# A change to a kernel

A Trainium2 kernel in raw Bass for eight cores. Each change is traced through the code before it is run; then its result is given, and at the end why.

## The inputs

The reference program's inputs, by name, type and shape, before any split over the cores:

~~~text
x: float32 [32, 128, 128]
ctx_1024: float32 [32, 120, 128]
itok_BxS2_0_2047: int32 [32, 120]
mask_SxS2_ik1: int32 [128, 120]
mask_1x1xSxS2_ik0: int32 [1, 1, 128, 120]
L0_xattn_Wq: float32 [128, 128]
L0_xattn_bq: float32 [128]
L0_xattn_Wk: float32 [128, 128]
L0_xattn_bk: float32 [128]
L0_xattn_Wv: float32 [128, 128]
L0_xattn_bv: float32 [128]
L0_xattn_Wp: float32 [128, 128]
L0_xattn_bp: float32 [128]
L0_ffn_fast_b: float32 [16, 16]
L0_ffn_w_fc: float32 [512, 128]
L0_ffn_w_proj: float32 [128, 512]
L0_ffn_u: float32 [512, 16]
L0_ffn_v: float32 [16, 128]
L0_ffn_gate: float32 []
L1_xattn_Wq: float32 [128, 128]
L1_xattn_Wk: float32 [128, 128]
L1_xattn_Wv: float32 [128, 128]
L1_ffn_Wg: float32 [128, 8]
L1_ffn_gamma: float32 [8, 128]
L1_ffn_beta: float32 [8, 128]
L1_ffn_W1: float32 [8, 128, 512]
L1_ffn_b1: float32 [8, 512]
L1_ffn_W2: float32 [8, 512, 128]
L1_ffn_b2: float32 [8, 128]
L2_xattn_Wq: float32 [8, 8]
L2_xattn_Wk: float32 [8, 8]
L2_xattn_Wv: float32 [8, 8]
L2_xattn_Wo: float32 [128, 128]
L2_xattn_bo: float32 [128]
L2_ffn_norm_g: float32 [128]
L2_ffn_norm_b: float32 [128]
L2_ffn_slot_g: float32 [128]
L2_ffn_slot_b: float32 [128]
L2_ffn_scale: float32 [1]
L2_ffn_slot_embeds: float32 [16, 64, 128]
L2_ffn_Wg: float32 [16, 128, 256]
L2_ffn_bg: float32 [16, 256]
L2_ffn_Wu: float32 [16, 128, 256]
L2_ffn_bu: float32 [16, 256]
L2_ffn_Wd: float32 [16, 256, 128]
L2_ffn_bd: float32 [16, 128]
L3_xattn_Wq: float32 [128, 128]
L3_xattn_bq: float32 [128]
L3_xattn_Wk: float32 [128, 128]
L3_xattn_bk: float32 [128]
L3_xattn_Wv: float32 [128, 128]
L3_xattn_bv: float32 [128]
L3_xattn_Wo: float32 [128, 128]
L3_xattn_bo: float32 [128]
L3_ffn_scale: float32 [128]
L3_ffn_centroids: float32 [8, 128]
L3_ffn_up_w: float32 [8, 128, 512]
L3_ffn_down_w: float32 [8, 256, 128]
~~~

## The kernel

This version passes the check below. Parts that the changes do not touch are left out, as marked.

~~~python
from contextlib import ExitStack
import numpy as np
import concourse.bass as bass
from concourse import mybir
F32 = mybir.dt.float32
BF16 = mybir.dt.bfloat16
F16 = mybir.dt.float16
I32 = mybir.dt.int32
ALU = mybir.AluOpType
ACT = mybir.ActivationFunctionType
AX = mybir.AxisListType
NCORES = 8
# ... lines 13 to 15 left out
T = NB * N
H, HD = 16, 8
E1, F1 = 8, 512
E2, SL2, F2 = 16, 64, 256
NS = E2 * SL2
E3, F3 = 8, 256
# ... lines 22 to 25 left out
BLK = 32
# ... lines 27 to 38 left out
EARLY, N_EARLY = columns(wk0=D, wv0=D, wq0=D, wp0=D, idn=128, bd=D)
KEEP, N_KEEP = columns(rank=E1, selh=H, sel=E1, v1=D, wg1=E1, gamma=E1, beta=E1, b2=E1, b1=4 * E1, norm_g=1,
                       norm_b=1, slot_g=1, slot_b=1, scale3=1, bd=E2, cent=E3, bgu=4 * E2, bq3=1, bk3=1)
MID, N_MID = columns(fc=F0, pj=F0, q1=D, k1=D, o2=D, slots=NS // 128 * D)
LATE, N_LATE = columns(q3=D, k3=D, v3=D, o3=D)
TINY, N_TINY = columns(fbt=R0, v=D, ut=F0, q8=HD, k8=HD, v8=HD, e8=D)
ROWS = ("L0_xattn_bq", "L0_xattn_bk", "L0_xattn_bv", "L0_xattn_bp", "L2_xattn_bo", "L3_xattn_bv", "L3_xattn_bo")
PER = {}
def per(stage, **counts):
    for name, n in counts.items():
        PER[f"{stage}_{name}"] = n
# ... lines 50 to 61 left out
per("m3", xx=1, xpt=3, ds_ps=1, top=7, oh_ps=1, oht=1, mk_ps=E3, xm=E3, up_ps=2 * E3,
    silu=2 * E3, sg=2 * E3, hm=2 * E3, high=2 * E3, low=2 * E3, dn_ps=2 * E3, yt=1, y_ps=1, out=1, stored=1)
RUN = dict(a2=dict(at=0), a3=dict(at=1), m1=dict(mn=0, my=0), m2=dict(mn=1), m3=dict(mn=2, my=1))
CHUNK, PIECE = 2048, 512
# ... lines 66 to 77 stand in the diff
    first = sum(n for step, n in counts.items() if step < (e, c))
    return range(min(first, PIECES), min(first + counts.get((e, c), 0), PIECES))
M3LAG = 3
# ... lines 81 to 85 left out
M3N = 11 + 4 * E3 + 2 * M3LAG + 1
def turn(stage):
    def v(name, k):
        return PER[name] * RUN.get(stage, {}).get(name[:2], 0) + k
    return v
def build(nc, t, out):
    ctx = ExitStack()
    with ctx:
# ... lines 94 to 97 left out
        sem = semaphores("", PER)
        loaded = semaphores("loaded_", ("x", "ct", "early", "rows", "c", "keep", "mid", "tiny", "mask", "late", "select",
                                        "w1", "w2", "bounce0", "bounce1"))
        made = semaphores("made_by_", PREP)
        chain = semaphores("chain_", ("vector", "pool"))
        def by(name):
            return made[next(engine for engine, names in PREP.items() if name in names)]
        def ready(name, k=1):
            engine, names = next((engine, names) for engine, names in PREP.items() if name in names)
            return made[engine], [n for n, x in enumerate(names, 1) if x == name][k - 1]
        W1 = sb("W1", [D, E1, F1])
# ... lines 109 to 116 left out
        SET = sb("SET", [D, NS])
# ... lines 118 to 122 left out
        EAR = sb("EAR", [128, N_EARLY])
# ... lines 124 to 133 left out
        def vec(name, k=0, n=1):
            at, _ = KEEP[name]
            return KEP[:, at + k:at + k + n]
# ... lines 137 to 139 left out
        IDN = early("idn")
# ... lines 141 to 147 left out
        CSQ = sb("CSQ", [D, E3])
        SGB = sb("SGB", [D, 2])
        IDB = sb("IDB", [128, 128], BF16)
        ONE = sb("ONE", [128, 128])
# ... lines 152 to 167 left out
        AQT = sb("AQT", [128, NB, D])
# ... lines 169 to 181 left out
        def aa(at, n, *shape):
            return part(AA, at, n, shape)
        QK = aa(0, 1024, 2, NB, D)
        VV = aa(1024, NB * (D + 1), NB, D + 1)
        KVM = aa(1600, NB * 144, NB, 144)
        QKM = aa(2240, 128)
        QKS = aa(2368, 128)
# ... lines 189 to 194 stand in the diff
        PTT = aa(3584, 512, NB, N)
        V1 = aa(4096, 512, NB, D)
        SQT = aa(2048, 512, NB, N)
        NM1 = aa(4608, NB)
        SM1 = aa(4616, NB)
        RM1 = aa(4624, NB)
        MH = sb("MH", [128, NB, D])
        MHT = sb("MHT", [128, NB, D])
        CWT = sb("CWT", [2 * E1, T], F16)
# ... lines 204 to 211 left out
        YT = aa(0, 512)
        ACC = ma(6656, 512, NB, N)
        SLS = ma(0, 4096).bitcast(F16).rearrange("p (e a n) -> p e a n", e=E2, a=2)
# ... lines 215 to 272 left out
        def tiny(name, rows=R0):
            at, n = TINY[name]
            return TIN[0:rows, at:at + n]
        ABS = SET[:, :].rearrange("p (a f) -> p a f", a=2)
# ... lines 277 to 289 left out
        def bank(k, lo=0, hi=512, rows=128):
            return PS[0:rows, k, lo:hi]
# ... lines 292 to 298 left out
        def _(pool):
# ... lines 300 to 311 left out
            pool.memset(VV[:, :, D:D + 1], 1.0).then_inc(by("ones"), 1)
            a1 = turn("a1")
            pool.wait_ge(*ready("ones"))
            rstd(a1, "a1", 0)
            pool.wait_ge(loaded["rows"], 16)
# ... lines 317 to 319 left out
            def split(stage, src):
                high, low = (VA[stage][:, :, :, at:at + HD].rearrange("p b h d -> p (b h) d") for at in (0, HD + 1))
                src = src.rearrange("p b (h d) -> p (b h) d", h=H)
                made = f"va{stage[1]}"
                pool.tensor_copy(high, src).then_inc(by(made), 1)
                pool.wait_ge(*ready(made, 1))
                pool.tensor_tensor(low, src, high, ALU.subtract).then_inc(by(made), 1)
            pool.wait_ge(loaded["ct"], 16)
            pool.wait_ge(*ready("k2h"))
            pool.tensor_tensor(KHL["a2"][:, 1, :], CT[:, :, :].rearrange("p b n -> p (b n)"), KHL["a2"][:, 0, :],
                               ALU.subtract).then_inc(by("k2l"), 1)
            pool.wait_ge(loaded["c"], 16)
            split("a2", C[:, :, :])
            own = [0]
            def step(ins):
# ... lines 335 to 340 stand in the diff
            step(pool.tensor_tensor(half, half, w, ALU.subtract))
            step(pool.tensor_tensor(half, half, w, ALU.add))
            pool.tensor_tensor(WPJ[:, :, :].rearrange("p c d -> p (c d)"), half, scale, ALU.mult).then_inc(by("wpj"), 1)
            rstd(a1, "a1", 1)
            pool.wait_ge(*ready("slot_mv"))
            pool.tensor_tensor(SRS, SRS, EXPO[:, :], ALU.pow).then_inc(by("slot_rs"), 1)
            pool.wait_ge(*ready("slot_rs"))
            for k in range(8):
                last = pool.tensor_scalar(SE[:, k, :], SE[:, k, :], SMV[:, k, 0:1], SRS[:, k:k + 1], ALU.subtract, ALU.mult)
            last.then_inc(by("slot_xn"), 1)
            rstd(a1, "a1", 2)
            pool.wait_ge(loaded["w1"], 16)
            pool.wait_ge(loaded["keep"], 16)
            def gain(k):
                for e in range(E1 // 2 * k, E1 // 2 * k + E1 // 2):
                    last = pool.tensor_scalar(W1G[:, e % (E1 // 2), :], W1[:, e, :], vec("gamma", e), WS, ALU.mult, ALU.mult)
                last.then_inc(by("w1g"), 1)
# ... lines 358 to 360 left out
            def attention(stage, bias):
                v = turn(stage)
# ... lines 363 to 366 left out
                for u in range(UNITS - LAST):
# ... lines 368 to 370 left out
                    pool.tensor_tensor(ETL[u % 3][0:S2], ET[u % 2][0:S2], ETH[u % 3][0:S2], ALU.subtract).then_inc(sem["at_etl"], 1)
# ... lines 372 to 380 left out
            def m2():
                v = turn("m2")
                rstd(v, "mn")
                for s in range(M2N):
# ... lines 385 to 391 left out
                    if j == 0 and 0 <= k < 8:
                        pool.wait_ge(sem["m2_high"], v("m2_high", k + 1))
                        dst = SLS[:, 2 * k:2 * k + 2, :, :]
                        pool.tensor_tensor(dst[:, :, 1, :], SLT[k % 2], dst[:, :, 0, :], ALU.subtract).then_inc(sem["m2_low"], 1)
                    e, j = divmod(s - M2E, 3)
                    n = 2 * e + j - 1
                    if j < 2 and 0 <= n < 2 * E2:
                        pool.wait_ge(sem["m2_high"], v("m2_high", 8 + n + 1))
                        dst = HTS[n // 2 % 2][:, n % 2, :, :]
                        pool.tensor_tensor(dst[:, 1, :], HT[n // 2 % 2][:, n % 2, :], dst[:, 0, :], ALU.subtract).then_inc(sem["m2_low"], 1)
            def m3():
                v = turn("m3")
                rstd(v, "mn")
                for s in range(M3N):
# ... lines 406 to 410 left out
                    if j == 0 and 0 <= n < 2 * E3:
                        pool.wait_ge(sem["m3_high"], v("m3_high", n + 1))
                        pool.tensor_tensor(HMS[n % 4][:, 1, :], HM[n % 2], HMS[n % 4][:, 0, :], ALU.subtract).then_inc(sem["m3_low"], 1)
# ... lines 414 to 419 left out
        def _(act):
            def copy(dst, src, name):
                act.activation(dst, src, ACT.Copy).then_inc(sem[name], 1)
            def wait(name, k=1):
                act.wait_ge(sem["a1_" + name], k)
            act.dma_start(CT[:, :, :], t["ct"]).then_inc(loaded["ct"], 16)
            act.wait_ge(loaded["ct"], 16)
            act.activation(KHL["a2"][:, 0, :], CT[:, :, :].rearrange("p b n -> p (b n)"), ACT.Copy).then_inc(by("k2h"), 1)
# ... lines 428 to 432 left out
            act.wait_ge(*ready("ones"))
            act.wait_ge(*ready("tiny_ps"))
            act.activation(FBV, bank(6, 0, D, R0), ACT.Copy).then_inc(by("fbv"), 1)
            act.activation(A8X, bank(6, 128, 128 + HD, HD), ACT.Copy).then_inc(by("a8x"), 1)
            act.wait_ge(loaded["mid"], 16)
            act.activation(ABS.rearrange("p a f -> p (a f)"), RAW[:, 0:2 * F0], ACT.Abs).then_inc(by("abs"), 1)
            wait("q", 3)
            act.activation(QK[:, 0, :, :], QK[:, 0, :, :], ACT.Exp).then_inc(sem["a1_exp"], 1)
            act.wait_ge(*ready("a1w_ps"))
            act.activation(A1[:, :], bank(7, 0, 128), ACT.Copy).then_inc(by("a1w"), 1)
            act.wait_ge(*ready("scales"))
            act.activation(HALF[:, 0, :], SCL[0], ACT.Copy, scale=0.5)
            act.activation(HALF[:, 1, :], SCL[1], ACT.Copy, scale=0.5).then_inc(by("half"), 1)
            wait("qt_ps")
            copy(AQT[:, :, :], bank4(2), "a1_qt")
            act.wait_ge(*ready("o2_ps"))
            act.activation(W2O[:, :], bank(6, 384, 512), ACT.Copy).then_inc(by("o2"), 1)
            wait("ot_ps")
            copy(ANT[:, :, :], bank4(2), "a1_ot")
# ... lines 452 to 457 stand in the diff
                wait("h_ps", c + 1)
                if c >= 2:
                    wait("sq", c - 1)
                act.activation(R1[:, c % 2, :], bank((1, 2, 3, 0)[c]), ACT.Relu).then_inc(sem["a1_relu"], 1)
            def keys(stage, k):
                made = f"ke{stage[1]}"
                act.wait_ge(*ready(made + "_ps", k + 1))
                act.activation(KE[stage][:, k, :], bank(KEY_BANKS[stage][k], 0, NB * S2), ACT.Copy).then_inc(by(made), 1)
            for k in range(NK):
                keys("a2", k)
            def high(k):
                act.wait_ge(*ready("beta_ps"))
                act.wait_ge(*ready("w1g", k + 1))
                act.activation(W1S[:, E1 // 2 * k:E1 // 2 * k + E1 // 2, 0:F1], W1G, ACT.Copy).then_inc(by("w1h"), 1)
# ... lines 472 to 476 left out
            act.activation(AQT[:, :, :], bank4(1), ACT.Copy, scale=float(D) ** -0.5).then_inc(sem["a1_t_sb"], 1)
# ... lines 478 to 487 left out
            for k in range(2):
                act.wait_ge(*ready("set_ps", k + 1))
                act.activation(SET[:, 512 * k:512 * k + 512], bank(5 + k), ACT.Identity, bias=SGB[:, 1:2],
                               scale=SGB[:, 0:1]).then_inc(by("set"), 1)
            def attention(stage):
# ... lines 493 to 498 left out
                act.activation(QHL[:, 0, :], bank(1), ACT.Identity, bias=0.0 if stage == "a2" else vec("bq3")).then_inc(sem["at_qh"], 1)
# ... lines 500 to 529 left out
            def m1():
                v = turn("m1")
                for s in range(M1N):
# ... lines 533 to 537 left out
                    if s >= 11:
# ... lines 539 to 550 left out
                        for p in pieces(e, c):
                            chunk = p // (CHUNK // PIECE)
                            act.wait_ge(loaded[f"bounce{chunk % 2}"], 16 * (chunk // 2 + 1))
                            src, high_half, _ = piece(p)
                            act.activation(high_half, src, ACT.Copy, scale=WS).then_inc(by("wh"), 1)
# ... lines 556 to 567 left out
            def m2():
# ... lines 569 to 571 left out
                for s in range(M2N):
                    if s == 0:
                        act.wait_ge(sem["mn_xh_ps"], v("mn_xh_ps", 1))
                        act.activation(MHT[:, :, :], bank4(0), ACT.Identity, bias=vec("norm_b"),
                                       scale=vec("norm_g")).then_inc(sem["m2_xpt"], 1)
                    e, j = divmod(s - M2E, 3)
                    n = 2 * e + j - 1
                    if j < 2 and 0 <= n < 2 * E2:
# ... lines 580 to 582 left out
                        act.activation(HTS[n // 2 % 2][:, n % 2, 0, :], HT[n // 2 % 2][:, n % 2, :], ACT.Copy).then_inc(sem["m2_high"], 1)
                    if 0 <= e < E2 and j < 2:
# ... lines 585 to 587 left out
                        act.activation(GL[e % 2][:, j, :], bank(GU[e % 2][j], 0, 256), ACT.Gelu, scale=1.0 / WS,
                                       bias=vec("bgu", 2 * e + j)).then_inc(sem["m2_gelu"], 1)
# ... lines 590 to 635 left out
            def m3():
                v = turn("m3")
                OHT = CWT.bitcast(BF16)
                for s in range(M3N):
                    if s == 4:
                        act.wait_ge(sem["mn_xh_ps"], v("mn_xh_ps", 1))
                        act.activation(MHT[:, :, :], bank4(1), ACT.Copy, scale=vec("scale3")).then_inc(sem["m3_xpt"], 1)
                        act.activation(SQT[:, :, :], bank4(1), ACT.Square, scale=vec("scale3")).then_inc(sem["m3_xpt"], 1)
                        act.activation(MHS[:, 0, :], bank(1), ACT.Copy, scale=vec("scale3")).then_inc(sem["m3_xpt"], 1)
# ... lines 645 to 656 left out
                    if j == 0 and 0 <= n < 2 * E3:
# ... lines 658 to 660 left out
                        act.activation(HMS[n % 4][:, 0, :], HM[n % 2], ACT.Copy).then_inc(sem["m3_high"], 1)
                    if s == M3N - 3:
                        act.wait_ge(sem["m3_dn_ps"], v("m3_dn_ps", 2 * E3))
                        act.activation(YT3[:, :, :], bank4(4), ACT.Copy, scale=0.5 * WS ** -2).then_inc(sem["m3_yt"], 1)
# ... lines 665 to 670 left out
        def _(dve):
            own = [0]
            def step(ins):
                own[0] += 1
                ins.then_inc(chain["vector"], 1)
                dve.wait_ge(chain["vector"], own[0])
# ... lines 677 to 695 left out
            def low(k):
                dve.wait_ge(*ready("w1h", k + 1))
                half = slice(E1 // 2 * k, E1 // 2 * k + E1 // 2)
                dve.tensor_tensor(W1S[:, half, F1:2 * F1], W1G, W1S[:, half, 0:F1], ALU.subtract).then_inc(by("w1l"), 1)
            def a1():
# ... lines 701 to 704 left out
                dve.wait_ge(loaded["x"], 16)
                stats(v, "a1", 0, x)
                norm(v, "a1", 0, x)
                dve.wait_ge(loaded["rows"], 16)
# ... lines 709 to 712 left out
                dve.tensor_tensor(kq, bank4(3, 128, S2), BC[0:S2, BK0, :].unsqueeze(1).to_broadcast([S2, NB, D]),
                                  ALU.add).then_inc(sem["a1_k"], 1)
                after("k", 1)
                step(dve.tensor_reduce(high, heads, AX.X, ALU.max))
                dve.tensor_tensor(heads, heads, high.unsqueeze(2).to_broadcast([S2, 64, HD]), ALU.subtract).then_inc(sem["a1_k"], 1)
                after("kv_ps", 2)
                dve.wait_ge(*ready("ones"))
# ... lines 720 to 724 left out
                dve.tensor_tensor(q, bank4(2), BC[:, BQ0, :].unsqueeze(1).to_broadcast([128, NB, D]), ALU.add).then_inc(sem["a1_q"], 1)
                after("q", 1)
                dve.tensor_reduce(QKM[:, 0:64], qheads, AX.X, ALU.max).then_inc(sem["a1_q"], 1)
                after("q", 2)
                dve.tensor_tensor(qheads, qheads, QKM[:, 0:64].unsqueeze(2).to_broadcast([128, 64, HD]),
                                  ALU.subtract).then_inc(sem["a1_q"], 1)
                after("kexp")
                dve.tensor_reduce(total, heads, AX.X, ALU.add).then_inc(sem["a1_kn"], 1)
                after("kn", 1)
                dve.reciprocal(inverse, total).then_inc(sem["a1_kn"], 1)
                after("exp")
                dve.tensor_reduce(QKS[:, 0:64], qheads, AX.X, ALU.add).then_inc(sem["a1_qk"], 1)
                after("kn", 2)
                dve.tensor_tensor(heads, heads, inverse.unsqueeze(2).to_broadcast([S2, 64, HD]), ALU.mult).then_inc(sem["a1_kn"], 1)
                after("qk", 1)
                dve.reciprocal(QKR[:, 0:64], QKS[:, 0:64]).then_inc(sem["a1_qk"], 1)
                after("qk", 2)
                dve.tensor_tensor(qheads, qheads, QKR[:, 0:64].unsqueeze(2).to_broadcast([128, 64, HD]),
                                  ALU.mult).then_inc(sem["a1_qk"], 1)
                dve.wait_ge(*ready("sums_ps"))
# ... lines 745 to 747 left out
                dve.wait_ge(loaded["early"], 16)
                dve.wait_ge(*ready("tiny_ps"))
# ... lines 750 to 758 left out
                dve.wait_ge(*ready("half"))
                dve.wait_ge(loaded["mid"], 16)
                w = RAW[:, 0:2 * F0].rearrange("p (a f) -> p a f", a=2)
                dve.tensor_tensor(ABS, w, HALF, ALU.is_gt)
                dve.scalar_tensor_tensor(HALF, w, -1.0, HALF, ALU.mult, ALU.is_gt).then_inc(by("compared"), 1)
                dve.wait_ge(*ready("compared"))
                w, half = RAW[:, 0:F0], HALF[:, 0, :]
                step(dve.tensor_tensor(ABS[:, 0, :], ABS[:, 0, :], half, ALU.subtract))
                step(dve.tensor_tensor(ABS[:, 0, :], ABS[:, 0, :], w, ALU.subtract))
                for h in range(2):
                    after("num_ps", h + 1)
                    ps = bank((0, 1)[h]).rearrange("p (b n) -> p b n", b=2)
                    last = dve.reciprocal(DIN[:, 2 * h:2 * h + 2, :], ps[:, :, D:D + H])
                last.then_inc(sem["a1_o"], 1)
                after("o", 1)
# ... lines 774 to 776 left out
                        last = dve.tensor_tensor(OO[:, 2 * h + b, :].rearrange("p (h d) -> p h d", h=H),
                                                 ps[:, b, 0:D].rearrange("p (h d) -> p h d", h=H),
                                                 DIN[:, 2 * h + b, :].unsqueeze(2).to_broadcast([128, H, HD]), ALU.mult)
                last.then_inc(sem["a1_o"], 1)
                after("o", 2)
                dve.tensor_tensor(OO[:, :, :], OO[:, :, :], QK[:, 0, :, :], ALU.add).then_inc(sem["a1_o"], 1)
                step(dve.tensor_tensor(ABS[:, 0, :], ABS[:, 0, :], w, ALU.add))
                step(dve.tensor_tensor(ABS[:, 0, :], ABS[:, 0, :], SCL[0], ALU.mult))
                dve.wait_ge(*ready("low_ps"))
                dve.scalar_tensor_tensor(WFC[:, :], bank(7), GATE, ABS[:, 0, :], ALU.mult, ALU.add).then_inc(by("wfc"), 1)
                dve.wait_ge(*ready("bda_ps"))
                dve.tensor_tensor(BDA[:, :], bank(4, 0, D), early("bd"), ALU.mult).then_inc(by("bda"), 1)
# ... lines 789 to 803 left out
                dve.wait_ge(loaded["keep"], 16)
                dve.wait_ge(loaded["mask"], 32)
                dve.tensor_copy(IDB[:, :], IDN)
                dve.tensor_copy(SEL[:, :], vec("sel", 0, E1)[0:2 * E1])
                dve.tensor_reduce(NEGL[:, :], IDN.rearrange("p (g a h) -> p a g h", g=4, a=2)[:, 1, :, :], AX.XY, ALU.max, negate=True)
# ... lines 809 to 813 left out
                dve.tensor_scalar(SGB[:, :], vec("slot_g", 0, 2), SCALE2, None, ALU.mult).then_inc(by("sgb"), 1)
                dve.tensor_scalar(BUS[:, :], vec("bgu", 2 * E2, 2 * E2), WS, None, ALU.mult)
                dve.tensor_scalar(CM2[:, :], vec("cent", 0, E3), -2.0, None, ALU.mult)
                dve.tensor_tensor(CSQ[:, :], vec("cent", 0, E3), vec("cent", 0, E3), ALU.mult).then_inc(by("cents"), 1)
                dve.wait_ge(*ready("k3h"))
                dve.scalar_tensor_tensor(KHL["a3"][:, 1, :], bank(7, 0, NB * S2), vec("bk3"), KHL["a3"][:, 0, :], ALU.add,
                                         ALU.subtract).then_inc(by("k3l"), 1)
# ... lines 821 to 829 left out
                dve.wait_ge(*ready("beta_ps"))
                dve.tensor_tensor(B1P[:, :], bank(6, 136, 136 + 4 * E1), vec("b1", 0, 4 * E1), ALU.add)
                dve.tensor_copy(CSB[:, :], bank(6, 168, 168 + E3)).then_inc(by("b1p"), 1)
# ... lines 833 to 848 left out
            def attention(stage, prev):
# ... lines 850 to 857 left out
                if stage == "a2":
                    dve.tensor_tensor(QHL[:, 1, :], bank(1), QHL[:, 0, :], ALU.subtract).then_inc(sem["at_ql"], 1)
                else:
                    dve.scalar_tensor_tensor(QHL[:, 1, :], bank(1), vec("bq3"), QHL[:, 0, :], ALU.add,
                                             ALU.subtract).then_inc(sem["at_ql"], 1)
# ... lines 863 to 891 left out
                for u in range(UNITS - LAST, UNITS):
                    after("exp", 2 * u + 2)
                    after("pv_ps", u - 2)
                    dve.tensor_tensor(ETL[u % 3][0:S2], ET[u % 2][0:S2], ETH[u % 3][0:S2], ALU.subtract).then_inc(sem["at_etd"], 1)
# ... lines 896 to 912 left out
            def m1():
# ... lines 914 to 920 left out
                for s in range(M1N):
# ... lines 922 to 958 left out
                    for p in pieces(*divmod(s - 11, 4)):
                        dve.wait_ge(*ready("wh", p + 1))
                        src, high_half, low_half = piece(p)
                        dve.scalar_tensor_tensor(low_half, src, WS, high_half, ALU.mult, ALU.subtract).then_inc(by("wl"), 1)
# ... lines 963 to 979 left out
            def m2():
# ... lines 981 to 986 left out
                for s in range(M2N):
# ... lines 988 to 1015 left out
                    if s == M2X + 1:
# ... lines 1017 to 1022 left out
                        dve.tensor_tensor(HLF[:, :, 1], MX4, MXH, ALU.subtract).then_inc(sem["m2_less"], 1)
# ... lines 1024 to 1037 left out
            def m3():
# ... lines 1039 to 1045 left out
                for s in range(M3N):
                    head(s, v, x, 1e-6, "at_done", 2)
                    if s == 6:
# ... lines 1049 to 1060 left out
                        dve.tensor_tensor(MHS[:, 1, :], MHT[:, :, :].rearrange("p b n -> p (b n)"), MHS[:, 0, :],
                                          ALU.subtract).then_inc(sem["m3_top"], 1)
# ... lines 1063 to 1085 left out
            attention("a2", "m1_done")
# ... lines 1087 to 1090 left out
        def _(pe):
            mm = pe.matmul
            def flip(k, src, rows=128, cols=128, n=4):
                for b in range(n):
                    last = pe.transpose(PS[0:cols, k, rows * b:rows * b + rows], src[0:rows, b, :], IDN[0:rows, 0:rows])
                return last
            def turned(k, src, name, first):
                for b in range(NB):
# ... lines 1099 to 1104 stand in the diff
            def thrice(dst, w, cols, at, src, start, stop):
                mm(dst, w[:, at:at + 128], src[:, 0, :], start=start, stop=False)
                mm(dst, w[:, at:at + 128], src[:, 1, :], start=False, stop=False)
                return mm(dst, w[:, cols + at:cols + at + 128], src[:, 0, :], start=False, stop=stop)
            def a1():
                def after(name, k=1):
# ... lines 1111 to 1127 stand in the diff
                    mm(dst, SELX[:, SEL_KL, k, :], KHL[stage][:, 1, :], start=False, stop=True).then_inc(by(f"ke{stage[1]}_ps"), 1)
                pe.wait_ge(loaded["ct"], 16)
                pe.wait_ge(loaded["early"], 16)
# ... lines 1131 to 1135 left out
                pe.wait_ge(loaded["tiny"], 16)
                e8 = tiny("e8", HD)
                mm(bank(6, 0, D, R0), tiny("fbt"), tiny("v"), start=True, stop=True)
# ... lines 1139 to 1144 stand in the diff
                inc(last, "q_ps")
                pe.wait_ge(*ready("ones"))
                pe.wait_ge(*ready("abs"))
                mm(bank(7, 0, 128), mid("q1"), mid("k1"), start=True, stop=True).then_inc(by("a1w_ps"), 1)
                mm(bank(4), ONE[:, :], ABS[:, 0, :], start=True, stop=True)
# ... lines 1150 to 1155 stand in the diff
                for h in range(2):
                    for b in range(2):
                        last = mm(bank((1, 3)[h], 256 * b, 256 * b + D + 1), QK[0:S2, 1, 2 * h + b, :],
# ... lines 1159 to 1161 left out
                pe.wait_ge(*ready("a1w"))
                pe.wait_ge(*ready("fbv"))
                mm(bank(7), FBV, tiny("ut"), start=True, stop=True).then_inc(by("low_ps"), 1)
                pe.wait_ge(*ready("a8x"))
                pe.wait_ge(*ready("half"))
                mm(bank(4, 0, D), e8, A8X.unsqueeze(1).to_broadcast([HD, H, HD]), start=True, stop=True).then_inc(by("bda_ps"), 1)
                pe.wait_ge(*ready("bdv"))
                mm(bank(6, 384, 512), BDV, mid("o2"), start=True, stop=True).then_inc(by("o2_ps"), 1)
                after("kvm")
                after("qt")
                for h in range(2):
                    for b in range(2):
# ... lines 1174 to 1187 stand in the diff
                inc(turned(0, AN, "a1_xn", NB + 1), "xn_ps")
                after("xnt", 2)
                pe.wait_ge(*ready("wfc"))
                for c in range(4):
                    inc(mm(bank((1, 2, 3, 0)[c]), WFC[:, 128 * c:128 * c + 128], ANT[:, :, :], start=True, stop=True), "h_ps")
                pe.wait_ge(loaded["select"], 16)
                pe.wait_ge(*ready("half"))
                pe.wait_ge(*ready("k2l"))
                keys("a2", 0)
                pe.wait_ge(*ready("bda"))
                keys("a2", 1)
                after("sq", 4)
                pe.wait_ge(*ready("wpj"))
                for b in range(NB):
                    for c in range(4):
# ... lines 1203 to 1212 stand in the diff
                inc(last, "v1_ps")
                after("xnt", 3)
                mm(bank(1), A1[:, :], ANT[:, :, :], start=True, stop=True).then_inc(sem["a1_t_ps"], 1)
                after("t_sb")
                for b in range(NB):
                    last = mm(bank(3, S2 * b, S2 * b + S2), AQT[:, b, :], CT[:, b, :], start=True, stop=True)
                inc(last, "s_ps")
                pe.wait_ge(*ready("k3l"))
# ... lines 1221 to 1226 stand in the diff
                inc(last, "pt_ps")
                for k, done in enumerate((1, 2)):
                    pe.wait_ge(*ready("ke3", done))
                    keys("a3", 2 + k)
                pe.wait_ge(*ready("ke3", NK))
# ... lines 1232 to 1239 left out
                pe.wait_ge(*ready("slot_xn"))
# ... lines 1241 to 1243 left out
            def attention(stage):
                v = turn(stage)
                def after(name, k=1):
                    pe.wait_ge(sem["at_" + name], v("at_" + name, k))
                if stage == "a2":
                    pe.wait_ge(*ready("masks"))
                    pe.wait_ge(*ready("consts"))
                    pe.wait_ge(*ready("ke2", NK))
                    pe.wait_ge(*ready("va2", 2))
                    pe.wait_ge(*ready("bda"))
                else:
                    pe.wait_ge(*ready("ke3", NK))
                    pe.wait_ge(*ready("va3", 2))
# ... lines 1257 to 1261 left out
                mm(bank(1), BDA[:, :] if stage == "a2" else late("q3"), ANT[:, :, :], start=True, stop=True).then_inc(sem["at_q_ps"], 1)
# ... lines 1263 to 1269 left out
                def maxima(b):
# ... lines 1271 to 1273 left out
                    pe.transpose(bank(6, 0, N), MXR.rearrange("p c h -> p (c h)"), IDN).then_inc(sem["at_mxt_ps"], 1)
                def scores(b, r):
# ... lines 1276 to 1282 left out
                    for k in range(NK):
                        for i, j in enumerate(js):
                            rows = slice(BLK * j, BLK * j + BLK)
# ... lines 1286 to 1289 left out
                def turned_scores(u):
# ... lines 1291 to 1298 left out
                    for k in range(NK):
                        for a, dst in enumerate(banks):
                            rows = slice(BLK * (2 * r + a), BLK * (2 * r + a) + BLK)
                            mm(bank(dst, N * k, N * k + N, S2), ke[rows, k, S2 * b:S2 * b + S2], QE[rows, k, N * b:N * b + N],
                               start=(stage == "a3" and k == 0), stop=False)
                def less_maxima(u):
# ... lines 1305 to 1308 left out
                    for k in range(NK):
                        for a, dst in enumerate(banks):
                            j = 2 * r + a
                            rows = slice(BLK * j, BLK * j + BLK)
                            h = NK * j + k
                            last = mm(bank(dst, N * k, N * k + N, S2), SELH[rows, h:h + 1].to_broadcast([BLK, S2]),
                                      NMX[rows, b, :], start=False, stop=(k == NK - 1))
# ... lines 1316 to 1332 left out
                warm(2, 5)
                scores(0, 1)
                warm(2, 5)
                for u in range(UNITS):
                    b, r = divmod(u, 2)
                    if b + 1 < NB:
                        scores(b + 1, r)
                    turned_scores(u)
                    if r == 0:
                        maxima(b)
                    if u == 0:
                        warm(4, 4)
                    if u >= 3:
# ... lines 1346 to 1349 left out
                warm(2, 6)
# ... lines 1351 to 1353 left out
                for b in range(NB):
                    last = mm(bank(1, 128 * b, 128 * b + 128), ANT[:, b, :], W2O[:, :] if stage == "a2" else late("o3"),
                              start=True, stop=True)
                last.then_inc(sem["at_proj_ps"], 1)
            def m1():
# ... lines 1359 to 1361 left out
                for s in range(M1N):
                    if s == 5:
                        pe.wait_ge(loaded["w2"], 16)
# ... lines 1365 to 1367 left out
                        pe.wait_ge(*ready("w1l", 1))
                        pe.wait_ge(*ready("b1p", 1))
                    if s == 11 + 4 * E1 // 2:
                        pe.wait_ge(*ready("w1l", 2))
                    if s == 3:
                        turned(1, MH, "mn_xh", v("mn_xh", 1)).then_inc(sem["mn_xh_ps"], 1)
                    if s == 11 + 1:
                        turned(0, AN, "my_xn", v("my_xn", 1)).then_inc(sem["m1_xn_ps"], 1)
                    if s == 11 + 3:
                        after("xht", 2)
                        for b in range(NB):
                            last = mm(bank(2, E1 * b, E1 * b + E1), ANT[:, b, :], WGT, start=True, stop=True)
                        last.then_inc(sem["m1_sc_ps"], 1)
                    if s >= 11:
                        e, c = divmod(s - 11, 4)
                        if e < E1:
# ... lines 1384 to 1389 left out
                            flat = MHT[:, :, :].rearrange("p b n -> p (b n)").bitcast(F16)
# ... lines 1391 to 1415 left out
            def m2():
# ... lines 1417 to 1419 left out
                for s in range(M2N):
                    if s == 0:
                        warm(5, 14)
                        turned(0, MH, "mn_xh", v("mn_xh", 1)).then_inc(sem["mn_xh_ps"], 1)
                        pe.wait_ge(*ready("set", 2))
# ... lines 1425 to 1503 left out
            def m3():
# ... lines 1505 to 1508 left out
                def mask(e):
                    mm(bank(e % 2), IDB[0:E3, e:e + 1].to_broadcast([E3, 128]), OHT[0:E3, :], start=True,
                       stop=True).then_inc(sem["m3_mk_ps"], 1)
                for s in range(M3N):
                    if s == 5:
                        pe.wait_ge(*ready("cents", 1))
                    if s == 3:
                        warm(5, 14)
                        turned(1, MH, "mn_xh", v("mn_xh", 1)).then_inc(sem["mn_xh_ps"], 1)
                    if s == 5:
                        after("xpt", 2)
                        for b in range(NB):
                            dst = bank(2, E3 * b, E3 * b + E3)
                            mm(dst, MHT[:, b, :], CM2[:, :], start=True, stop=False)
                            last = mm(dst, SQT[:, b, :], ONE[:, 0:E3], start=False, stop=True)
                        last.then_inc(sem["m3_ds_ps"], 1)
                    if s == 7:
                        after("top", 6)
                        for b in range(NB):
                            last = pe.transpose(bank(3, 128 * b, 128 * b + 128, E3), SMALL[:, 3, b, :], IDN)
                        last.then_inc(sem["m3_oh_ps"], 1)
                    if s == 9:
                        after("oht")
                    if s == 10:
                        for e in range(2):
                            mask(e)
                    if s == M3N - 2:
                        after("yt")
                        flip(5, YT3).then_inc(sem["m3_y_ps"], 1)
                    e, j = divmod(s - 11, 4)
                    if 0 <= e < E3 and j % 2 == 0:
                        c = j // 2
# ... lines 1541 to 1550 left out
                        if c == 0 and e + 2 < E3:
# ... lines 1552 to 1554 left out
                    if j == 0 and 0 <= n < 2 * E3:
                        after("low", n + 1)
                        thrice(bank(4), WBS[:, n // 2, :], F3, 128 * (n % 2), HMS[n % 4], n == 0,
                               n == 2 * E3 - 1).then_inc(sem["m3_dn_ps"], 1)
# ... lines 1559 to 1565 left out
        def _(sp):
            def load(name, dst):
                sp.dma_start(dst, t[name]).then_inc(loaded[name], 16)
# ... lines 1569 to 1577 left out
            sp.dma_start(MKI[:, 0, :], t["mask1"]).then_inc(loaded["mask"], 16)
            sp.dma_start(MKI[:, 1, :], t["mask2"]).then_inc(loaded["mask"], 16)
# ... lines 1580 to 1582 left out
            for i in range(SPLIT // CHUNK):
                if i >= 2:
                    sp.wait_ge(*ready("wl", CHUNK // PIECE * (i - 1)))
                sp.dma_start(BOUNCE[i % 2], t["split"][:, CHUNK * i:CHUNK * i + CHUNK]).then_inc(loaded[f"bounce{i % 2}"], 16)
# ... lines 1587 to 1589 left out
def kernel(**inputs):
# ... lines 1591 to 1610 left out
    every = dict(
        early=pack(EARLY, 128, wk0=g["L0_xattn_Wk"].T, wv0=g["L0_xattn_Wv"].T, wq0=g["L0_xattn_Wq"].T, wp0=g["L0_xattn_Wp"].T,
                   idn=eye, bd=(head[:, None] == head[None, :]).astype(np.float32)),
        keep=pack(KEEP, 128, rank=np.tile(np.arange(E1, 0, -1, dtype=np.float32), (128, 1)),
                  selh=np.tile(eye[0:H, 0:H], (2, 1)),
                  sel=np.tile(eye[0:E1, 0:E1], (2, 1)), v1=g["L1_xattn_Wv"].T, wg1=g["L1_ffn_Wg"], gamma=g["L1_ffn_gamma"].T,
                  beta=g["L1_ffn_beta"].T, b2=g["L1_ffn_b2"].T, b1=cols(g["L1_ffn_b1"]), norm_g=cols(g["L2_ffn_norm_g"]),
# ... lines 1618 to 1627 left out
        rows=np.concatenate([g[name].reshape(-1) for name in ROWS] + [g["L0_ffn_gate"].reshape(1), g["L2_ffn_scale"].reshape(1)])[None],
        select=np.stack([select(0, 1), select(2), select(0, 2), select(1)], axis=1),
        mask1=g["mask_SxS2_ik1"], mask2=g["mask_1x1xSxS2_ik0"].reshape(N, S2),
        w1=g["L1_ffn_W1"].transpose(1, 0, 2), w2=g["L1_ffn_W2"].reshape(E1, F1 // 128, 128, D).transpose(2, 0, 1, 3),
# ... lines 1632 to 1650 left out
~~~

## The check

Each version is built for the chip and then run in the instruction-level simulator with its race detector on. The run must end, and the outputs must be finite and agree with the reference within bounds. A version can fail by a data race, a semaphore race, a deadlock, NaN or inf, wrong values, a read of memory that it has not written, or a refusal by the build. The simulator fills memory that was never written with NaN and refuses most reads of bytes that still belong to an earlier tile.

## Change 1, to the kernel above

~~~diff
--- before.py
+++ after.py
@@ -66,12 +66,12 @@
 SPLIT = 3 * E2 * F2 + 2 * E3 * F3 + E3 * F3
 PIECES = SPLIT // PIECE
 PREP = dict(
-    pool=("ones", "k2l", "va2", "va2", "wpj", "slot_rs", "slot_xn", "w1g", "va3", "va3", "w1g"),
-    scalar=("k2h", "fbv", "a8x", "abs", "a1w", "half", "o2", "k3h", "ke2", "ke2", "ke2", "ke2", "w1h", "ke3", "ke3", "ke3", "ke3", "set", "set",
+    pool=("ones", "k2l", "va2", "va2", "betas", "wpj", "slot_rs", "slot_xn", "w1g", "va3", "va3", "w1g"),
+    scalar=("k2h", "fbv", "a8x", "abs", "a1w", "half", "o2", "k3h", "betar", "ke2", "ke2", "ke2", "ke2", "w1h", "ke3", "ke3", "ke3", "ke3", "set", "set",
             "w1h") + ("wh",) * PIECES,
     vector=("scales", "bdv", "compared", "wfc", "bda", "slot_stats", "slot_aggr", "slot_mv", "consts", "masks", "sgb", "cents",
             "k3l", "b1p", "w1l", "v3", "w1l") + ("wl",) * PIECES,
-    tensor=("tiny_ps", "a1w_ps", "sums_ps", "low_ps", "bda_ps", "o2_ps", "k3_ps", "ke2_ps", "ke2_ps", "beta_ps", "ke2_ps", "ke2_ps",
+    tensor=("tiny_ps", "a1w_ps", "sums_ps", "low_ps", "bda_ps", "o2_ps", "betar_ps", "k3_ps", "ke2_ps", "ke2_ps", "beta_ps", "ke2_ps", "ke2_ps",
             "ke3_ps", "ke3_ps", "ke3_ps", "ke3_ps", "v3_ps", "set_ps", "set_ps"))
 def pieces(e, c):
     counts = {(i, j): 2 if j == 2 else 1 for i in range(1, E1 + 1) for j in range(4) if (i, j) > (1, 0)}
@@ -189,6 +189,7 @@
         QKR = aa(2496, 128)
         OO = aa(2624, 512, NB, D)
         DIN = aa(3136, NB * H, NB, H)
+        BETAS = QKM
         R1 = aa(0, 1024, 2, T)
         R2 = aa(1024, 2048, 4, T)
         SS = aa(3072, NB * S2, NB, S2)
@@ -335,6 +336,12 @@
                 own[0] += 1
                 ins.then_inc(chain["pool"], 1)
                 pool.wait_ge(chain["pool"], own[0])
+            pool.wait_ge(loaded["keep"], 16)
+            pool.wait_ge(sem["a1_q"], 3)
+            pool.wait_ge(sem["a1_k"], 2)
+            step(pool.memset(BETAS, 0.0))
+            pool.tensor_copy(BETAS.rearrange("p (g r) -> p r g", g=4)[:, 0:2, :],
+                             vec("beta", 0, E1).rearrange("p (r g) -> p r g", r=2)).then_inc(by("betas"), 1)
             w, half, scale = mid("pj"), HALF[:, 1, :], SCL[1]
             pool.wait_ge(*ready("compared"))
             step(pool.tensor_tensor(half, ABS[:, 1, :], half, ALU.subtract))
@@ -452,6 +459,8 @@
             act.wait_ge(loaded["keep"], 16)
             act.wait_ge(*ready("k3_ps"))
             act.activation(KHL["a3"][:, 0, :], bank(7, 0, NB * S2), ACT.Identity, bias=vec("bk3")).then_inc(by("k3h"), 1)
+            act.wait_ge(*ready("betar_ps"))
+            act.activation(AQT[:, :, :].rearrange("p b n -> p (b n)"), bank(5), ACT.Copy).then_inc(by("betar"), 1)
             wait("xn_ps", 2)
             copy(ANT[:, :, :], bank4(0), "a1_xnt")
             for c in range(4):
@@ -1099,6 +1108,10 @@
                     pe.wait_ge(sem[name], first + b)
                     last = pe.transpose(bank(k, 128 * b, 128 * b + 128), src[:, b, :], IDN)
                 return last
+            def warm_up(k, n):
+                table = EAR[:, 0:256].bitcast(F16)
+                for _ in range(n):
+                    mm(bank(k), table[:, 0:128], table, start=True, stop=True)
             def warm(k, n):
                 for _ in range(n):
                     mm(bank(k), SELX[:, SEL_QH, 0, :], SELX[:, SEL_QH, :, :], start=True, stop=True)
@@ -1111,17 +1124,18 @@
                     pe.wait_ge(sem["a1_" + name], k)
                 def inc(ins, name):
                     ins.then_inc(sem["a1_" + name], 1)
-                def beta(experts):
-                    pe.wait_ge(loaded["keep"], 16)
-                    pe.wait_ge(loaded["w1"], 16)
-                    pe.wait_ge(*ready("o2"))
-                    for e in experts:
-                        for c in range(4):
-                            last = mm(bank(6, 136 + 4 * e + c, 137 + 4 * e + c), W1[:, e, 128 * c:128 * c + 128], vec("beta", e),
-                                      start=True, stop=True)
-                    if experts[-1] == E1 - 1:
-                        pe.wait_ge(*ready("cents"))
-                        mm(bank(6, 168, 168 + E3), ONE[:, :], CSQ[:, :], start=True, stop=True).then_inc(by("beta_ps"), 1)
+                def beta_rows(r):
+                    for g in range(4):
+                        last = mm(bank(5)[BLK * g:BLK * g + BLK, :], BETAS[:, BLK * g:BLK * g + BLK], W1[:, 4 * r + g, :],
+                                  start=(r == 0), stop=(r == 1))
+                    return last
+                def beta_columns():
+                    rows = IDN.rearrange("p (g r) -> p r g", g=4)[:, 0:2, :]
+                    b1 = bank(6, 136, 136 + 4 * E1).rearrange("p (r g c) -> p r g c", r=2, g=4)
+                    for c in range(4):
+                        mm(b1[:, :, :, c], AQT[:, c, :], rows, start=True, stop=True)
+                    pe.wait_ge(*ready("cents"))
+                    mm(bank(6, 168, 168 + E3), ONE[:, :], CSQ[:, :], start=True, stop=True).then_inc(by("beta_ps"), 1)
                 def keys(stage, k):
                     dst = bank(KEY_BANKS[stage][k], 0, NB * S2)
                     mm(dst, SELX[:, SEL_KH, k, :], KHL[stage][:, 0, :], start=True, stop=False)
@@ -1139,6 +1153,7 @@
                 mm(bank(6, 128, 128 + HD, HD), tiny("q8", HD), tiny("k8", HD), start=True, stop=True)
                 mm(bank(6, 256, 384), e8, tiny("v8", HD).unsqueeze(1).to_broadcast([HD, H, HD]), start=True,
                    stop=True).then_inc(by("tiny_ps"), 1)
+                warm_up(2, 5)
                 after("xnt", 1)
                 for b in range(NB):
                     last = mm(bank(2, 128 * b, 128 * b + 128), ANT[:, b, :], early("wq0"), start=True, stop=True)
@@ -1150,6 +1165,7 @@
                 for c in range(4):
                     last = mm(bank(5, 0, D), ONE[:, :], ABS[:, 1, D * c:D * c + D], start=(c == 0), stop=(c == 3))
                 last.then_inc(by("sums_ps"), 1)
+                warm_up(1, 6)
                 after("kn", 3)
                 after("vv")
                 after("qk", 3)
@@ -1174,14 +1190,16 @@
                         last = mm(bank((0, 1)[h], 256 * b, 256 * b + D + H), AQT[:, 2 * h + b, :], KVM[:, 2 * h + b, :],
                                   start=True, stop=True)
                     inc(last, "num_ps")
-                beta(range(2))
+                pe.wait_ge(*ready("betas"))
+                pe.wait_ge(loaded["w1"], 16)
+                beta_rows(0)
                 after("o", 3)
                 inc(flip(2, OO), "ot_ps")
                 after("ot")
                 for b in range(NB):
                     last = mm(bank(3, 128 * b, 128 * b + 128), ANT[:, b, :], early("wp0"), start=True, stop=True)
                 inc(last, "proj_ps")
-                beta(range(2, 4))
+                beta_rows(1).then_inc(by("betar_ps"), 1)
                 pe.wait_ge(loaded["late"], 16)
                 pe.wait_ge(*ready("wfc"))
                 mm(bank(7, 0, NB * S2), late("k3"), CT[:, :, :], start=True, stop=True).then_inc(by("k3_ps"), 1)
@@ -1203,10 +1221,13 @@
                         last = mm(bank(1, 128 * b, 128 * b + 128), R2[:, c, 128 * b:128 * b + 128], WPJ[:, c, :],
                                   start=(c == 0), stop=(c == 3))
                 inc(last, "dn_ps")
-                beta(range(4, E1))
+                pe.wait_ge(*ready("o2"))
+                pe.wait_ge(*ready("betar"))
+                beta_columns()
                 for k in (2, 3):
                     pe.wait_ge(*ready("ke2", k - 1))
                     keys("a2", k)
+                warm_up(0, 5)
                 inc(turned(0, AN, "a1_xn", 2 * NB + 1), "xn_ps")
                 for b in range(NB):
                     last = mm(bank(2, 128 * b, 128 * b + 128, S2), CT[:, b, :], vec("v1", 0, D), start=True, stop=True)
@@ -1221,6 +1242,7 @@
                 for k, done in enumerate((3, 4)):
                     pe.wait_ge(*ready("ke2", done))
                     keys("a3", k)
+                warm_up(0, 5)
                 after("p")
                 for b in range(NB):
                     last = pe.transpose(bank(0, 128 * b, 128 * b + 128, S2), SS[:, b, :], IDN)
~~~

### Trace

1. Hunks in order.
- PREP gains `betas` (pool), `betar` (scalar) and `betar_ps` (tensor).
- `BETAS = QKM` aliases AA columns 2240 to 2367.
- Pool gains three waits, a memset and a strided copy of `vec("beta", 0, E1)`.
- Scalar gains a copy of bank 5 into AQT.
- PE gains `warm_up`, which reads EAR as F16.
- `beta(...)` is replaced by `beta_rows` (bank 5) and `beta_columns` (bank 6, columns 136 to 167).
- `warm_up` is called on banks 2, 1, 0 and 0.
- The three `beta(range(...))` calls become `beta_rows(0)`, `beta_rows(1)` and `beta_columns()`.

2. Do the shared counters still match issue order?
- Pool: the two `va2` increments of `split("a2", ...)`, then `betas`, then `wpj`. This agrees with PREP.
- Scalar: `o2`, `k3h`, `betar`, then the `ke2` copies. This agrees.
- PE: `o2_ps`, then `beta_rows(1)` as `betar_ps`, then `k3_ps`, two `ke2_ps`, `beta_ps`, two `ke2_ps`. This agrees.
`ready` derives its values from the lists, so no count has shifted.

3. Can the new waits form a cycle? Pool waits for `keep`, `a1_q` 3 and `a1_k` 2. The q increments are the add, the max and the subtract on DVE, and none follows a wait on `betas`. The old PE code also waited for `keep` and `w1` directly after `num_ps`. Scalar waits for `k3_ps` and then `betar_ps`; PE issues the latter first. PE waits for `betar` only after the `dn_ps` work, and scalar issues `betar` before its relus. The printed lines contain no cycle. Most of the load queue is left out.

4. Does the BETAS memset overwrite live QKM data? Columns 0 to 63 are last read by the q subtract, which makes `a1_q` 3. The k side's `high` is defined in left-out lines; its printed reader makes `a1_k` 2. Both are awaited, and `step` orders the memset before the copy. The next printed tenant of those columns is R2 (1024 to 3071), computed from R1. The relu that fills R1 stands on scalar after `act.wait_ge(*ready("betar_ps"))`, so BETAS has been read by then.

5. AQT. Its earlier readers are the `num_ps` matmuls, which PE issues before `beta_rows`. The Trainium skill, on the tensor engine, states that matmuls start and complete in program order, so `betar_ps` covers those reads. The next write, for `a1_t_sb`, takes bank 1 after the `t_ps` matmul, which PE issues after `beta_columns`. Its exact wait lies among left-out lines.

6. Bank 5. The `sums_ps` result is read for `scales`; scalar waits for `scales` before `half`, and PE waits for `half` before `bda_ps`, hence before `beta_rows(0)`. Could `keys("a2", 0)` overwrite bank 5 during the scalar read? KEY_BANKS is left out. Even so, PE first waits for `after("xnt", 2)`, and scalar issues that copy after the `betar` copy. Scalar's queue is strict FIFO, so this order holds whichever bank it is.

7. Shapes. BETAS viewed as `(g r)` with g=4 has r of length 32; `[:, 0:2, :]` is [128, 2, 4], matching beta viewed as `(r g)` with r=2. Thus BETAS[:, 32g + r] = beta[4r + g], and all other columns are zero. Each row matmul has K=128, M=32, N=512, and its output starts at partition 32g, a legal column tile. Its output fills exactly one 2 KiB bank. In `beta_columns` the moving operand is [128, 2, 4] and the output is eight stepped columns, which fits.

8. Does each row hold its own expert's product? Trip r=0, g=0 uses stationary BETAS[:, 0:32] and moving W1[:, 0, :] with `start=True`. Column 0 is beta[0] and column 1 is beta[4], so
 row 0 = beta[0]·W1[0], row 1 = beta[4]·W1[0].
Trip r=1, g=0 uses the same BETAS[:, 0:32], because that slice does not depend on r. The moving operand is W1[:, 4, :], `start=False`, the same 32 partitions and columns. The written bits are set, so it adds:
 row 0 = beta[0]·(W1[0] + W1[4]), row 1 = beta[4]·(W1[0] + W1[4]).
The last trip, g=3, gives row 96 = beta[3]·(W1[3] + W1[7]) and row 97 = beta[7]·(W1[3] + W1[7]).

9. Does the later selection discard the cross terms? `rows` picks partition 32g + r for column (r, g), giving out[f, r, g, c] = AQT[32g + r, c, f]. That is the mixed row itself. The cross term was summed into the same element, so no selection can remove it. The removed `beta` computed W1[e]ᵀ·beta[e] for each expert alone. B1P is now `bank(6, 136, ...) + b1` with a foreign product in all 32 columns. The values are finite and wrong for any nonzero beta and partner weights.

10. `warm_up`. PE has already waited for `loaded["early"]`, so EAR[:, 0:256] is written, and it bitcasts to [128, 512] F16. Low halves of fp32 weights can form F16 NaN or inf patterns, so scratch bank 2 may receive NaN. The following q matmul has `start=True` and covers all 512 columns, so that result is overwritten unread. Whether the simulator objects to a NaN in discarded PSUM is not shown; this is a real second risk.

11. `warm_up(1, 6)` stands before `after("vv")`. If the L0 value product sits in bank 1, DVE could still be reading it, with no printed wait on PE to order that. The matmul lines with its bank are left out, so this stays open. `warm_up(2, 5)` precedes q in bank 2. For the first bank 0 call, the previous contents were read by the relus, and `after("sq", 4)` follows those. The second precedes the transpose into bank 0; `after("t_sb")` and the left-out lines bear on that bank.

12. Weighing. Counters, aliases and the bank 5 reuse close on printed lines. The accumulation in `beta_rows` is certain on every schedule: expert e's bias picks up beta[e] times the weights of its partner four away. The NaN scratch and the bank 1 question come earlier in time but rest on unseen behaviour or unseen lines. The forecast is finite but wrong values through B1P.

Verdict before the run: it gives wrong values (chance of passing: 6 in 100).

### Result

The version produced NaN or inf.

~~~text
NonfiniteError: EAR has 272 nan elements, 1.66015625%
~~~

## Trying a fix

Step 10 found it: 1.66015625% of 16384 is 272, matching the 128 by 128 F16 stationary from EAR's weights. IDN's F16 halves are only 0 and 1.875. Step 8's mixed products are mended too: experts 4 to 7 go first; experts 0 to 3 then overwrite row 32g alone.

~~~diff
--- before.py
+++ after.py
@@ -1110,7 +1110,7 @@
                 return last
             def warm_up(k, n):
-                table = EAR[:, 0:256].bitcast(F16)
+                table = IDN.bitcast(F16)
                 for _ in range(n):
-                    mm(bank(k), table[:, 0:128], table, start=True, stop=True)
+                    mm(bank(k), table[:, 0:128], table.unsqueeze(1).to_broadcast([128, 2, 256]), start=True, stop=True)
             def warm(k, n):
                 for _ in range(n):
@@ -1126,7 +1126,8 @@
                     ins.then_inc(sem["a1_" + name], 1)
                 def beta_rows(r):
+                    n = 1 if r else BLK
                     for g in range(4):
-                        last = mm(bank(5)[BLK * g:BLK * g + BLK, :], BETAS[:, BLK * g:BLK * g + BLK], W1[:, 4 * r + g, :],
-                                  start=(r == 0), stop=(r == 1))
+                        last = mm(bank(5)[BLK * g:BLK * g + n, :], BETAS[:, BLK * g:BLK * g + n], W1[:, 4 * (1 - r) + g, :],
+                                  start=True, stop=True)
                     return last
                 def beta_columns():
~~~

IDN lies in EAR, already awaited, so every warm-up operand is finite and still fills 512 columns. The second call of beta_rows clears written bits but keeps row 32g + 1, so each row holds its own expert's product, and the other rows stay zero. No count or space changes. The one-column matmul at partition 32g is a small build risk; the larger one is warm_up(1, 6), which may overwrite bank 1 while DVE still reads it. Chance of passing: 66 in 100.

The patched version passed the check.

The run confirms that the warm-up operand no longer stops the check, and no race was reported for `warm_up(1, 6)`; it was not run on a chip. For the check the patch cures the fault, and keeps every warm-up call. The new warm-up operand mends only what the checker refused, while the `beta_rows` hunk mends values that would be wrong on a chip too. The `beta_rows` hunk gives up accumulation in bank 5 and was never tested alone. "Step 10 found it" is too strong: step 10 placed the NaN in "scratch bank 2", not in the operand.

## Why change 1 failed

The deciding rule, read from the message, is that the checker refuses NaN in what a matmul reads, used or not. Before the change the printed lines read EAR only as whole fp32 words. On a chip the NaN alone likely harms no result: bank 2 is overwritten with `start=True` (the Trainium skill, on PSUM). The second fault's rule: a matmul without `start` adds where the written bit is set; one with it overwrites only its own output.

On a chip. Only the checker objects to this; by the code and the pages no harm to the result on a chip follows (not run).

The trace in hindsight. Step 10 had the right place but followed only the PSUM result, "overwritten unread", and set aside the operand. The check lists NaN or inf as a failure without limiting it to outputs.

It also left "can" uncounted. With arbitrary low halves, 8192 of them at about one in 32 make a NaN practically certain. Step 12 therefore ranked wrongly: it placed the NaN earlier in time, yet forecast finite values.

The second fault, in steps 8 and 9, holds by the code: `BETAS[:, BLK * g:BLK * g + BLK]` ignores r, and both passes accumulate into the same rows. The first run stopped before it could show, and no run met it without the NaN. The lines that show the readers of bank 1 before the `warm_up(1, 6)` call of step 11 are left out, so for that call only the run speaks.

To carry over. When a dummy matmul reads fp32 data through a 16-bit bitcast, count how many halves decode to NaN in that format, and treat the operand itself as checked even if its product is never read.
